# A change to a kernel

A Trainium2 kernel in raw Bass. Each change is traced through the code before it is run; then its result is given, and at the end why.

## The inputs

From the reference program:

~~~python
kernel_name = 'mk_lm_tower_d2_tok_ids768_r4_334291'
~~~

The reference program's inputs, by name, type and shape:

~~~text
x: int32 [2, 1024]
L0_tok_basin_coords: float32 [32000, 64]
L0_tok_proj_w: float32 [192, 64]
L0_tok_norm_w: float32 [192]
L0_attn_Wq: float32 [192, 12, 16]
L0_attn_bq: float32 [12, 16]
L0_attn_Wk: float32 [192, 12, 16]
L0_attn_bk: float32 [12, 16]
L0_attn_Wv: float32 [192, 12, 16]
L0_attn_bv: float32 [12, 16]
L0_attn_Wo: float32 [12, 16, 192]
L0_attn_bo: float32 [192]
L0_ffn_Ws: float32 [192, 8]
L0_ffn_bs: float32 [8]
L0_ffn_W1: float32 [8, 192, 768]
L0_ffn_b1: float32 [8, 768]
L0_ffn_W2: float32 [8, 768, 192]
L0_ffn_b2: float32 [8, 192]
L1_attn_W_in: float32 [192, 768]
L1_attn_b_in: float32 [768]
L1_attn_conv_w: float32 [384, 1, 4]
L1_attn_conv_b: float32 [384]
L1_attn_W_x: float32 [384, 32]
L1_attn_b_x: float32 [32]
L1_attn_W_dt: float32 [384, 384]
L1_attn_b_dt: float32 [384]
L1_attn_W_out: float32 [384, 192]
L1_attn_b_out: float32 [192]
L1_ffn_ln1_g: float32 [192]
L1_ffn_ln1_b: float32 [192]
L1_ffn_in_w: float32 [576, 192]
L1_ffn_in_b: float32 [576]
L1_ffn_out_w: float32 [192, 192]
L1_ffn_out_b: float32 [192]
L1_ffn_mlp_w1: float32 [192, 768]
L1_ffn_mlp_b1: float32 [768]
L1_ffn_mlp_w2: float32 [768, 192]
L1_ffn_mlp_b2: float32 [192]
L1_ffn_ln2_g: float32 [192]
L1_ffn_ln2_b: float32 [192]
L1_ffn_gate_w: float32 [4, 192]
L1_ffn_gate_b: float32 [4]
L1_ffn_exp_w1: float32 [4, 192, 768]
L1_ffn_exp_b1: float32 [4, 768]
L1_ffn_exp_w2: float32 [4, 768, 192]
L1_ffn_exp_b2: float32 [4, 192]
~~~

## The kernel

This version passes the check below. Parts that the changes do not touch are left out, as marked.

~~~python
from contextlib import ExitStack
import concourse.bass as bass
from concourse import mybir
F32 = mybir.dt.float32
BF16 = mybir.dt.bfloat16
F16 = mybir.dt.float16
I32 = mybir.dt.int32
ALU = mybir.AluOpType
ACT = mybir.ActivationFunctionType
AX = mybir.AxisListType.X
P = 128
B, S, D = 2, 1024, 192
T = B * S
DC, DH = 2, 96
G = 512
NG = T // G
NB = T // P
VOCAB, BASIN = 32000, 64
HEADS, HD = 12, 16
NH = B * HEADS
NO = 34
TERMS = 6
KA = TERMS * HD
KM = KA + 3
FF, FC = 768, 6
E0, E1 = 8, 4
TOPK = (1, 2)
R = 256
NT = [(T * k - E) // R + E for k, E in zip(TOPK, (E0, E1))]
DI, IC = 384, 3
NS = 8
C96 = {}
for _n in ("bq0", "bk0", "ln1_g", "ln1_b", "bq1", "bk1", "ln2_g", "ln2_b"):
    C96[_n] = 2 * len(C96)
N96 = 2 * len(C96)
C128 = {"b_in": 0, "conv_b": 3, "conv_w": 6, "mlp_b1": 18}
N128 = 24
ROW = {"bv0": 0, "bv1": D, "bo0": 2 * D, "bo1": 3 * D, "b_out": 4 * D, "mlp_b2": 5 * D, "norm_w": 6 * D, "bs": 7 * D, "gb": 7 * D + E0}
NROW = 7 * D + E0 + E1
RECURRING = [
    "counted", "slots_ready", "tile_experts", "xt_evac", "tile_turned", "y_evac", "y_stored0", "y_stored1", "combined",
    "b2_added", "b2_weighted", "bo_added", "cxT_ready", "cx_turned", "k_taken", "max_whole", "exp_router", "gates", "gates_rows",
    "gates_turned", "kq_0", "kq_1", "kq_2", "kq_3", "ln_done", "ln_dve", "ln_root", "ln_scaled", "ln_turned",
    "ln_var", "lo_d", "lo_p", "logits", "max_part", "max_split",  "max_turned", "mlp_added",
    "mlp_b2_added", "mlp_down", "mlp_gcol", "mlp_gelu", "mlp_up", "mlp_w0", "mlp_w1", "mlp_v0", "mlp_v1", "mrow_0", "mrow_1", "mrow_2",
    "mrow_3", "norm_done", "rc_ready", "o_evac", "o_turned", "pv_done", "qk_evac", "qk_hi", "qk_lo",
    "qk_mid", "qk_projected", "qk_rest", "qk_stored00", "qk_stored01", "qk_stored10", "qk_stored11", "router_dve", "shifted", "sk_done", "sq_done", "v_evac", "v_hi",
# ... lines 48 to 54 stand in the diff
    def __call__(self, ins):
        self.n += 1
        ins.then_inc(self.sem, 1)
        self.eng.wait_ge(self.sem, self.base + self.n)
def build(nc, A, out, stop):
    ctx = ExitStack()
    with ctx:
        def sb(name, shape, dt):
            return ctx.enter_context(nc.sbuf_tensor(name, shape, dt))
        sems = {}
        def sem(name):
            if name not in sems:
                sems[name] = ctx.enter_context(nc.semaphore(name))
            return sems[name]
        for name in RECURRING:
            sem(name)
        numbers = [sems[name].num for name in RECURRING]
        assert numbers == list(range(numbers[0], numbers[0] + len(numbers)))
        def clear(k):
            def wait(eng):
                eng.wait_ge(sem("cleared"), k)
            return dict(sp=lambda e: e.sem_clear(range(numbers[0], numbers[-1] + 1)).then_inc(sem("cleared"), 1),
                        pe=wait, act=wait, dve=wait, pool=wait)
        def dram(name, shape, dt):
            return nc.dram_tensor(name, shape, dt, kind="Internal").ap()
        ps = [ctx.enter_context(nc.psum_tensor(f"bank{i}", [P, 512], F32)) for i in range(0)]
        PS = ctx.enter_context(nc.psum_tensor("PS", [P, 8, 512], F32))
        H = sb("H", [P, NB, D], F32)
        XN = sb("XN", [DH, DC, T], F32)
        c96 = sb("c96", [DH, N96], F32)
        c128 = sb("c128", [P, N128], F32)
        rows = sb("rows", [P, NROW], F32)
        ident = sb("ident", [P, P], F32)
        zrow = sb("zrow", [P, D], F32)
        epsc = sb("epsc", [P, 2], F32)
        projT = sb("projT", [BASIN, D], F32)
        wqkv = [sb(f"wqkv{l}", [DH, DC, 3 * D], F32) for l in range(2)]
        wo = [sb(f"wo{l}", [DH, DC, D], F32) for l in range(2)]
        wr = [sb(f"wr{l}", [DH, DC, E], F32) for l, E in enumerate((E0, E1))]
        b2 = [sb(f"b2{l}", [E, D], F32) for l, E in enumerate((E0, E1))]
        join = sb("join", [P, NO], F32)
        upper = sb("upper", [P, P], F32)
        ones = sb("ones", [P, P], F32)
        smask = sb("smask", [P, 2, P], F32)
        iota = sb("iota", [P, max(NT)], F32)
        order = sb("order", [P, E0], F32)
        w_in = sb("w_in", [DH, DC, DI + NS], F32)
        w_x = sb("w_x", [P, IC, 72], F32)
        b_x = sb("b_x", [72, 1], F32)
        b_z = sb("b_z", [NS, 1], F32)
        w_out = sb("w_out", [NS, D], F32)
        ssum = sb("ssum", [P, 2, NS], F32)
        ARENA = 37700
        arena = sb("arena", [P, ARENA], F32)
        cur = [0]
        def at(shape, dt, reset=None):
            if reset is not None:
                cur[0] = reset
            n = 1
            for s in shape[1:]:
                n *= s
            words = n if dt in (F32, I32) else (n + 1) // 2
            o = cur[0]
            cur[0] += words
            assert cur[0] <= ARENA, (cur[0], ARENA)
            v = arena[0:shape[0], o:o + words]
            if dt != F32:
                v = v.bitcast(dt)
            if len(shape) > 2:
                names = "abcdef"[:len(shape) - 1]
                v = v.rearrange(f"p ({' '.join(names)}) -> p {' '.join(names)}", **{k: s for k, s in zip(names, shape[1:])})
            return v
        idx_in = at([P, NB], I32, 0)
        idx_f = at([P, NB], F32)
        idx_w = at([P, NB], F32)
        idx = at([P, NB], I32)
        emb = at([P, NB, BASIN], F32)
        embT = at([BASIN, T], F32)
        sq_e = at([P, D], F32)
        ms_e = at([P, NB], F32)
# ... lines 135 to 142 left out
        KQ = [[at([KM, S], BF16) for _ in range(4)] for _ in range(2)]
# ... lines 144 to 148 left out
        OS = at([P, 2, S], F32)
# ... lines 150 to 153 left out
        W1s = at([DH, 2, DC, FF], F32, 4096)
# ... lines 155 to 157 left out
        GC = at([P, 2, NB], F32)
# ... lines 159 to 177 left out
        XTT = at([DH, 2, DC, R], F32)
# ... lines 179 to 184 left out
        XC = at([P, IC, B, S + 3], F32, 4096)
        XV = at([P, IC, T], F32)
        XS = at([P, IC, T], F32)
# ... lines 188 to 191 left out
        REP = [at([P, S], F32) for _ in range(4)]
        UU = at([P, S], F32)
        HH = at([P, S], F32)
# ... lines 195 to 198 left out
        CXT = at([DH, DC, T], F32, mark)
        PR = at([P, 8, S], F32, mark)
        LO = at([P, 8, S], F16)
        parts = at([DH, 2, 3, DC, T], BF16, mark)
        QK = [[dram(f"{n}parts{l}", [NH, 3, HD, S], BF16) for n in "kq"] for l in range(2)]
# ... lines 204 to 208 left out
            s = sem("phase_left")
# ... lines 210 to 213 left out
        LOADS = [(c96[:, :], A["c96"]), (c128[:, :], A["c128"]), (rows[:, :], A["rows"]),
# ... lines 215 to 227 left out
        def embed_dve(v):
# ... lines 229 to 233 left out
            c(v.tensor_scalar(idx_w[:, :], idx_in[:, :], 0.0, float(VOCAB), ALU.is_lt, ALU.mult))
            c(v.tensor_tensor(idx_f[:, :], idx_in[:, :], idx_w[:, :], ALU.add))
            v.tensor_scalar(idx[:, :], idx_f[:, :], 0.0, float(VOCAB - 1), ALU.max, ALU.min).then_inc(sem("idx_ready"), 1)
            consts_loaded(v)
            for g in range(NG):
# ... lines 239 to 246 left out
            for b in range(NB):
                last = v.scalar_tensor_tensor(H[:, b, :], H[:, b, :], rr_e[:, b:b + 1], rows[:, o:o + D], ALU.mult, ALU.mult)
# ... lines 249 to 253 left out
        def embed_pe(pe):
            consts_loaded(pe)
            for g in range(NG):
# ... lines 257 to 267 left out
        def embed_act(act):
# ... lines 269 to 273 left out
            act.activation(rr_e[:, :], ms_e[:, :], ACT.Sqrt, bias=epsc[:, 1:2], scale=1.0 / D).then_inc(sem("rms_root"), 1)
        def ln_dve(v, n):
# ... lines 276 to 284 left out
            for b in range(NB):
                v.tensor_scalar(XT[:, b, :], H[:, b, :], MV[:, b, 0:1], RI[:, b:b + 1], ALU.subtract, ALU.mult)\
                 .then_inc(sem("ln_scaled"), 1)
        def ln_act(act, n, gain=None, bias=None):
            act.wait_ge(sem("ln_var"), 1)
            act.activation(RS[:, :], MV[:, :, 1], ACT.Sqrt, bias=epsc[:, 0:1]).then_inc(sem("ln_root"), 1)
            for j in range(NG * DC):
                g, k = j // DC, j % DC
                act.wait_ge(sem("ln_turned"), j + 1)
                dst, src = XN[:, k, g * G:(g + 1) * G], PS[0:DH, j, :]
                if gain is None:
                    ins = act.activation(dst, src, ACT.Copy)
                else:
                    ins = act.activation(dst, src, ACT.Identity, scale=c96[:, C96[gain] + k:C96[gain] + k + 1],
                                         bias=c96[:, C96[bias] + k:C96[bias] + k + 1])
                ins.then_inc(sem("ln_done"), 1)
        def ln_pe(pe, n):
            for j in range(NG * DC):
                g, k = j // DC, j % DC
                for q in range(4):
                    b = 4 * g + q
                    pe.wait_ge(sem("ln_scaled"), b + 1)
                    last = pe.transpose(PS[0:DH, j, q * P:(q + 1) * P], XT[:, b, k * DH:(k + 1) * DH], ident[:, :])
                last.then_inc(sem("ln_turned"), 1)
        NJ = 4 * NG
        def job(j):
            return 2 * (j // 8) + j % 2, j // 2 % 2, j // 4 % 2
        def qkv_pe(pe, l, n):
            for j in range(NJ):
                g, qk, ch = job(j)
                pe.wait_ge(sem("ln_done"), max(2 * g + 2, min(j, 3) + 1))
                if j >= 4:
                    pe.wait_ge(sem("qk_evac"), j - 3)
                col = (1 - qk) * D + ch * DH
                for k in range(DC):
# ... lines 320 to 322 left out
            for b in range(NB):
                if b >= 4:
                    pe.wait_ge(sem("v_evac"), b - 3)
                for k in range(DC):
# ... lines 327 to 329 left out
        def qkv_dve(v, l):
            for j in range(NJ + 1):
                if j < NJ:
                    g, qk, ch = job(j)
# ... lines 334 to 336 left out
                    o = C96[("bk", "bq")[qk] + str(l)] + ch
                    v.tensor_scalar(q32[:, j % 4, :], PS[0:DH, j % 4, :], c96[:, o:o + 1], (1.0, HD ** -0.5)[qk],
                                    ALU.add, ALU.mult).then_inc(sem("qk_evac"), 1)
# ... lines 340 to 344 left out
            for b in range(NB):
# ... lines 346 to 349 left out
                v.tensor_tensor(v32[:, b % 4, :], PS[:, 4 + b % 4, 0:D], rows[:, o:o + D], ALU.add).then_inc(sem("v_evac"), 1)
        def part(j, n):
            g, qk, ch = job(j)
            return parts[:, qk, n, ch, g * G:(g + 1) * G]
# ... lines 354 to 368 left out
        def qkv_pool(pool, l):
            pool.wait_ge(sem("ln_scaled"), NB)
# ... lines 371 to 387 left out
            for b in range(NB):
                last = pool.tensor_tensor(H[:, b, :], H[:, b, :], rows[:, o:o + D], ALU.add)
            last.then_inc(sem("bo_added"), 1)
        def qkv_sp(sp, l):
            for b in range(B):
                for ch in range(DC):
                    sp.wait_ge(sem("qk_lo"), 4 * (2 * b + ch + 1))
                    h0 = b * HEADS + 6 * ch
                    for qk in range(2):
                        for n in range(3):
                            sp.dma_start(QK[l][qk][h0:h0 + 6, n], parts[:, qk, n, ch, b * S:(b + 1) * S])\
                              .then_inc(sem(f"qk_stored{b}{ch}"), 16)
# ... lines 400 to 402 left out
        LO_AT = {"p": slice(0, 768), "d": slice(768, S)}
        LO_LAST = {"p": slice(0, 384), "d": slice(384, S)}
# ... lines 405 to 415 left out
        def turn_cx(pe, j):
            g, k = j // DC, j % DC
# ... lines 418 to 503 left out
        def copy_cx(act, j):
            g, k = j // DC, j % DC
# ... lines 506 to 562 left out
        def attn_dve(v, l):
# ... lines 564 to 594 left out
            def normalise(i, pair):
# ... lines 596 to 600 left out
                v.tensor_tensor(cx_at(i, pair).rearrange("p k (h d) -> p k h d", h=2), OT[:, :, 0:32].rearrange("p k (h d) -> p k h d", h=2),
                                RC[:, :, :].unsqueeze(3).broadcast_to([P, 8, 2, HD]), ALU.mult).then_inc(sem("norm_done"), 1)
# ... lines 603 to 629 left out
        def attn_sp(sp, l):
            def load(i, h):
                for qk in range(2):
# ... lines 633 to 636 left out
                    row = 0
                    for n in range(3):
                        t = 3 - n
                        a = src[n:n + 1].broadcast_to([t, HD, S]) if qk else src[0:t]
                        sp.dma_start(KQ[qk][h % 4][row:row + t * HD, :], a).then_inc(sem(f"kq_{h % 4}"), 16)
                        row += t * HD
# ... lines 643 to 664 left out
        def wo_pe(pe, l):
            pe.wait_ge(sem("norm_done"), NH // 2)
            for j in range(4, NG * DC):
                turn_cx(pe, j)
            for b in range(NB):
# ... lines 670 to 673 left out
                for k in range(DC):
                    last = pe.matmul(PS[:, CX_BANK[b % 8], 0:D], CXT[:, k, b * P:(b + 1) * P], wo[l][:, k, :], start=k == 0, stop=k == 1)
                last.then_inc(sem("wo_projected"), 1)
        def wo_act(act, l):
            for j in range(4, NG * DC):
                copy_cx(act, j)
        def wo_dve(v, l):
            v.wait_ge(sem("bo_added"), 1)
            for b in range(NB):
                v.wait_ge(sem("wo_projected"), b + 1)
                v.tensor_tensor(H[:, b, :], PS[:, CX_BANK[b % 8], 0:D], H[:, b, :], ALU.add).then_inc(sem("wo_added"), 1)
        def router_pe(pe, l, n):
            E = (E0, E1)[l]
            pe.wait_ge(sem("ln_done"), NG * DC)
            for b in range(NB):
                for k in range(DC):
# ... lines 690 to 705 left out
        def router_act(act, l):
# ... lines 707 to 711 left out
            for g in range(NG):
# ... lines 713 to 715 left out
        def router_dve(v, l):
# ... lines 717 to 723 left out
            def largest(m, out_sel):
                c(v.tensor_reduce(m, lg, AX, ALU.max))
                c(v.tensor_tensor(out_sel, lg, wide(m), ALU.is_equal))
                c(v.tensor_tensor(out_sel, out_sel, rank, ALU.mult))
# ... lines 728 to 731 left out
            c(v.tensor_tensor(lg, PS[:, 0, 0:NB * E].rearrange("p (b e) -> p b e", e=E),
                              rows[:, o:o + E].unsqueeze(1).broadcast_to([P, NB, E]), ALU.add))
# ... lines 734 to 736 left out
            else:
                c(v.scalar_tensor_tensor(lg, sel[:, 0], -3.0e38, lg, ALU.mult, ALU.add))
# ... lines 739 to 746 left out
            c(v.tensor_tensor_scan(INC[:, :], smask[:, l, :], CNT[:, :], 0.0, ALU.mult, ALU.add))
            c(v.tensor_scalar(TI[:, te], inc[:, :, KB - 1], float(R - 1), None, ALU.add))
            c(v.tensor_scalar(TI[:, te], TI[:, te], 8, None, ALU.logical_shift_right))
            c(v.tensor_copy(TF[:, te], TI[:, te]))
            c(v.tensor_tensor_scan(TINC[:, te], ones[:, te], TF[:, te], 0.0, ALU.mult, ALU.add))
            c(v.tensor_tensor(TB[:, te], TINC[:, te], TF[:, te], ALU.subtract))
            c(v.tensor_scalar(TB[:, te], TB[:, te], float(R), None, ALU.mult))
            c(v.tensor_tensor(inc, inc, cnt, ALU.subtract))
            c(v.tensor_tensor(inc, inc, TB[:, te].unsqueeze(2).broadcast_to([P, E, KB]), ALU.add))
            c(v.tensor_tensor(pos, PS[:, 1, 0:P].rearrange(eb, e=E), inc, ALU.add))
            c(v.tensor_tensor(pos, pos, SELF[:, :].rearrange(eb, e=E), ALU.mult))
            c(v.tensor_reduce(SLF[:, 0:KB], POS[:, :].rearrange("p (e b) -> p b e", e=E), AX, ALU.add))
# ... lines 759 to 762 left out
            c(v.tensor_reduce(TEF[:, 0:nt], GE[:, 0:nt, te], AX, ALU.add))
            v.tensor_scalar(TE[:, 0:nt], TEF[:, 0:nt], float(E - 1), None, ALU.min).then_inc(sem("tile_experts"), 1)
            v.wait_ge(sem("exp_router"), 1)
            if l == 0:
                c(v.tensor_reduce(t2[:, :], ex, AX, ALU.add))
                c(v.reciprocal(GK[:, 0, :], t2[:, :]))
                v.tensor_tensor(gt, sel[:, 0], wide(GK[:, 0, :]), ALU.mult).then_inc(sem("gates"), 1)
            else:
                c(v.tensor_scalar(t1[:, :], t2[:, :], 1.0, None, ALU.add))
                c(v.reciprocal(GK[:, 0, :], t1[:, :]))
                c(v.tensor_tensor(GK[:, 1, :], t2[:, :], GK[:, 0, :], ALU.mult))
                c(v.tensor_tensor(ex, sel[:, 1], wide(GK[:, 1, :]), ALU.mult))
                c(v.tensor_tensor(l2, sel[:, 0], wide(GK[:, 0, :]), ALU.mult))
                v.tensor_tensor(gt, ex, l2, ALU.add).then_inc(sem("gates"), 1)
            for b in range(NB):
                v.wait_ge(sem("b2_weighted"), b + 1)
                v.tensor_tensor(H[:, b, :], PS[:, 5 + b % 3, 0:D], H[:, b, :], ALU.add).then_inc(sem("b2_added"), 1)
# ... lines 780 to 844 left out
        def moe_pe(pe, l):
            def turn(i, x):
# ... lines 847 to 850 left out
                for k in range(DC):
# ... lines 852 to 854 left out
            def up(i, x):
# ... lines 856 to 858 left out
                for f in range(FC):
# ... lines 860 to 862 left out
                    for k in range(DC):
# ... lines 864 to 875 left out
            pe.wait_ge(sem("gates_rows"), NG)
# ... lines 877 to 887 left out
        def moe_act(act, l, gain=None, bias=None):
            def evac(i, x):
# ... lines 890 to 893 left out
                dst, src = XTT[:, s, :, :], PS[0:DH, s, :].rearrange("p (k n) -> p k n", k=DC)
                if gain is None:
                    ins = act.activation(dst, src, ACT.Copy)
                else:
                    for k in range(DC):
                        ins = act.activation(dst[:, k, :], src[:, k, :], ACT.Identity, scale=c96[:, C96[gain] + k:C96[gain] + k + 1],
                                             bias=c96[:, C96[bias] + k:C96[bias] + k + 1])
                ins.then_inc(sem("xt_evac"), 1)
            def gelu(i, x):
# ... lines 903 to 905 left out
                for f in range(FC):
                    act.wait_ge(sem("mlp_up"), 12 * i + 6 * x + f + 1)
                    act.activation(HT[:, s, f, 0:R], PS[:, 2 + (6 * x + f) % 4, 0:R], ACT.Gelu, bias=B1s[:, s, f:f + 1])\
# ... lines 909 to 933 left out
        def combine_dve(v, l):
            for n in range(TOPK[l] * NB):
# ... lines 936 to 939 left out
                v.scalar_tensor_tensor(H[:, b, :], YGT[:, n, :], GK[:, k, b:b + 1], H[:, b, :], ALU.mult, ALU.add).then_inc(sem("combined"), 1)
# ... lines 941 to 954 left out
                sp.dma_start(W1s[:, s, :, :].rearrange("p k n -> p (k n)"), of(w1)).then_inc(sem(f"mlp_w{s}"), 16)
                sp.dma_start(W2s[:, s, :, :].rearrange("p k n -> p (k n)"), of(w2)).then_inc(sem(f"mlp_w{s}"), 16)
                sp.dma_start(B1s[:, s, :], of(bb1)).then_inc(sem(f"mlp_w{s}"), 16)
            for e in range(min(E, 2)):
                load(0, e)
            if E > 2:
                def body(i):
                    for e in range(2):
                        sp.wait_ge(sem("mlp_down"), 32 * i + 16 * (e + 1))
                        load(i, e + 2)
                if E > 4:
                    with sp.Fori(0, E // 2 - 1) as i:
                        body(i)
                else:
                    body(0)
        def mlp_pe(pe, nm, E):
            def up(i, m):
                s, g = m // 4 % 2, m % 4
                if g == 0:
                    pe.wait_ge(sem(f"mlp_w{s}"), 48 * i + 48 * (m // 8 + 1))
                for f in range(FC):
                    n = 6 * m + f
                    if not (isinstance(i, int) and 48 * i + n < 4):
                        pe.wait_ge(sem("mlp_gelu"), 48 * i + n - 3)
                    for k in range(DC):
                        last = pe.matmul(PS[:, n % 4, :], W1s[:, s, k, f * P:(f + 1) * P], XN[:, k, g * G:(g + 1) * G],
                                         start=k == 0, stop=k == 1)
                    last.then_inc(sem("mlp_up"), 1)
            def down(i, m):
                s, g = m // 4 % 2, m % 4
                pe.wait_ge(sem("mlp_gelu"), 48 * i + 6 * (m + 1))
                for q in range(4):
                    n = 4 * m + q
                    if not (isinstance(i, int) and 32 * i + n < 4):
                        pe.wait_ge(sem("mlp_added"), 32 * i + n - 3)
                    for f in range(FC):
                        last = pe.matmul(PS[:, 4 + q, 0:D], HT[:, m % 2, f, q * P:(q + 1) * P], W2s[:, s, f, :],
                                         start=f == 0, stop=f == FC - 1)
                    last.then_inc(sem("mlp_down"), 1)
            up(0, 0)
            def body(i, n, lastb):
                for m in range(n):
                    if not (lastb and m == n - 1):
                        up(i, m + 1)
                    down(i, m)
            mlp_steps(pe, E, body)
        def mlp_act(act, nm, E):
            def body(i, n, lastb):
                for m in range(n):
                    s = m // 4 % 2
                    if not (isinstance(i, int) and 8 * i + m < 2):
                        act.wait_ge(sem("mlp_down"), 32 * i + 4 * (m - 1))
                    for f in range(FC):
                        act.wait_ge(sem("mlp_up"), 48 * i + 6 * m + f + 1)
                        act.activation(HT[:, m % 2, f, :], PS[:, (6 * m + f) % 4, :], ACT.Gelu, bias=B1s[:, s, f:f + 1])\
                           .then_inc(sem("mlp_gelu"), 1)
            mlp_steps(act, E, body)
        def mlp_dve(v, nm, E):
            def body(i, n, lastb):
                for m in range(n):
                    e, g = m // 4, m % 4
                    if g == 0 and E > 1:
                        if not (isinstance(i, int) and 2 * i + e < 2):
                            v.wait_ge(sem("mlp_added"), 32 * i + 16 * e - 16)
                        if isinstance(i, int):
                            src = GT[:, :, 2 * i + e:2 * i + e + 1]
                        else:
                            src = GT[:, :, bass.ds(2 * i + e, 1)]
                        v.tensor_copy(GC[:, e % 2, :].unsqueeze(2), src).then_inc(sem("mlp_gcol"), 1)
                        v.wait_ge(sem("mlp_gcol"), 2 * i + e + 1)
                    for q in range(4):
                        b = 4 * g + q
                        v.wait_ge(sem("mlp_down"), 32 * i + 4 * m + q + 1)
                        if not (isinstance(i, int) and 2 * i + e == 0):
                            v.wait_ge(sem("mlp_added"), 32 * i + 4 * m + q - 15)
                        if E > 1:
                            ins = v.scalar_tensor_tensor(H[:, b, :], PS[:, 4 + q, 0:D], GC[:, e % 2, b:b + 1], H[:, b, :], ALU.mult, ALU.add)
                        else:
                            ins = v.tensor_tensor(H[:, b, :], PS[:, 4 + q, 0:D], H[:, b, :], ALU.add)
                        ins.then_inc(sem("mlp_added"), 1)
            if E == 1:
                v.wait_ge(sem("mlp_b2_added"), 1)
            mlp_steps(v, E, body)
        def add_row(pool, row, name):
            o = ROW[row]
            pool.tensor_tensor(H[:, :, :], H[:, :, :], rows[:, o:o + D].unsqueeze(1).broadcast_to([P, NB, D]), ALU.add)\
                .then_inc(sem(name), 1)
        SCAN = dram("scan_rows", [4, B, NS, S], F32)
        def mamba_pe(pe):
            n = 0
            for g in range(NG):
                for c in range(IC + 1):
                    M = P if c < IC else NS
                    if n >= 4:
                        pe.wait_ge(sem("xz_evac"), n - 3)
                    for k in range(DC):
                        last = pe.matmul(PS[0:M, n % 4, :], w_in[:, k, c * P:c * P + M], XN[:, k, g * G:(g + 1) * G],
                                         start=k == 0, stop=k == 1)
                    last.then_inc(sem("xz_projected"), 1)
                    n += 1
            for g in range(NG):
                pe.wait_ge(sem("silu_done"), 3 * B if g >= 2 else 3)
                for k in range(IC):
                    last = pe.matmul(PS[0:72, 4 + g, :], w_x[:, k, :], XS[:, k, g * G:(g + 1) * G], start=k == 0, stop=k == IC - 1)
                last.then_inc(sem("dbc_projected"), 1)
            pe.wait_ge(sem("weighted_states"), 1)
            for g in range(NG):
                pe.matmul(PS[0:NS, g, :], ssum[:, g // 2, :], UU[:, g % 2 * G:(g % 2 + 1) * G], start=True, stop=True)\
                  .then_inc(sem("ys_summed"), 1)
            for b in range(NB):
                pe.wait_ge(sem("ys_gated"), b // 4 + 1)
                if b >= 4:
                    pe.wait_ge(sem("mamba_added"), b - 3)
                pe.matmul(PS[:, 4 + b % 4, 0:D], YG[:, b * P:(b + 1) * P], w_out[:, :], start=True, stop=True)\
                  .then_inc(sem("mamba_projected"), 1)
        def mamba_act(act):
            n = 0
            act.wait_ge(sem("pads_zeroed"), 1)
            for g in range(NG):
                b, o = g // 2, g % 2 * G
                for c in range(IC + 1):
                    act.wait_ge(sem("xz_projected"), n + 1)
                    if c < IC:
                        ins = act.activation(XC[:, c, b, 3 + o:3 + o + G], PS[:, n % 4, :], ACT.Identity,
                                             bias=c128[:, C128["b_in"] + c:C128["b_in"] + c + 1])
                    else:
                        ins = act.activation(ZT[:, g * G:(g + 1) * G], PS[0:NS, n % 4, :], ACT.Identity, bias=b_z[:, 0:1])
                    ins.then_inc(sem("xz_evac"), 1)
                    n += 1
            for b in range(B):
                for c in range(IC):
                    act.wait_ge(sem("conv_done"), 3 * b + c + 1)
                    act.activation(XS[:, c, b * S:(b + 1) * S], XV[:, c, b * S:(b + 1) * S], ACT.Silu).then_inc(sem("silu_done"), 1)
            act.activation(ZS[:, :], ZT[:, :], ACT.Silu).then_inc(sem("z_silu"), 1)
            act.wait_ge(sem("dbc_evac"), NG)
            act.activation(RT[0:NS, :], RT[0:NS, :], ACT.Sigmoid, scale=-1.0).then_inc(sem("decay_ready"), 1)
        def mamba_sp(sp):
            sp.wait_ge(sem("silu_done"), 4)
            for b in range(B):
                sp.dma_start(SCAN[3, b], XS[0:NS, 0, b * S:(b + 1) * S]).then_inc(sem("scan_stored"), 16)
            sp.wait_ge(sem("decay_ready"), 1)
            for q in range(3):
                for b in range(B):
                    sp.dma_start(SCAN[q, b], RT[32 * q:32 * q + NS, b * S:(b + 1) * S]).then_inc(sem("scan_stored"), 16)
            sp.wait_ge(sem("scan_stored"), 16 * 8)
            for q in range(4):
                for b in range(B):
                    src = SCAN[q, b]
                    if q < 3:
                        src = src.unsqueeze(0).broadcast_to([NS, NS, S])
                    else:
                        src = src.unsqueeze(1).broadcast_to([NS, NS, S])
                    sp.dma_start(REP[q][b * 64:(b + 1) * 64, :], src).then_inc(sem("scan_loaded"), 16)
        def mamba_dve(v):
            v.memset(XC[:, :, :, 0:3], 0.0).then_inc(sem("pads_zeroed"), 1)
            c = Chain(v, sem("mamba_dve"))
            w = lambda j, ch: c128[:, C128["conv_w"] + 3 * j + ch:C128["conv_w"] + 3 * j + ch + 1]
            for b in range(B):
                v.wait_ge(sem("xz_evac"), 8 * (b + 1))
                for j in range(4):
                    for ch in range(IC):
                        o, x = XV[:, ch, b * S:(b + 1) * S], XC[:, ch, b, j:j + S]
                        if j == 0:
                            cb = C128["conv_b"] + ch
                            ins = v.tensor_scalar(o, x, w(j, ch), c128[:, cb:cb + 1], ALU.mult, ALU.add)
                        else:
                            ins = v.scalar_tensor_tensor(o, x, w(j, ch), o, ALU.mult, ALU.add)
                        if j == 3:
                            ins.then_inc(sem("conv_done"), 1)
                        elif ch == IC - 1:
                            c(ins)
            for g in range(NG):
                v.wait_ge(sem("dbc_projected"), g + 1)
                v.tensor_scalar(RT[:, g * G:(g + 1) * G], PS[0:72, 4 + g, :], b_x[:, 0:1], None, ALU.add).then_inc(sem("dbc_evac"), 1)
            v.wait_ge(sem("scan_loaded"), 16 * 8)
            c(v.tensor_tensor(UU[:, :], REP[1][:, :], REP[3][:, :], ALU.mult))
            c(v.tensor_tensor_scan(HH[:, :], REP[0][:, :], UU[:, :], 0.0, ALU.mult, ALU.add))
            v.tensor_tensor(UU[:, :], HH[:, :], REP[2][:, :], ALU.mult).then_inc(sem("weighted_states"), 1)
            v.wait_ge(sem("z_silu"), 1)
            for g in range(NG):
                v.wait_ge(sem("ys_summed"), g + 1)
                v.tensor_tensor(YG[:, g * G:(g + 1) * G], PS[0:NS, g, :], ZS[:, g * G:(g + 1) * G], ALU.mult).then_inc(sem("ys_gated"), 1)
            v.wait_ge(sem("b_out_added"), 1)
            for b in range(NB):
                v.wait_ge(sem("mamba_projected"), b + 1)
                v.tensor_tensor(H[:, b, :], PS[:, 4 + b % 4, 0:D], H[:, b, :], ALU.add).then_inc(sem("mamba_added"), 1)
        def store_sp(sp):
            sp.wait_ge(sem("phase_left"), 5 * nphase[0])
            sp.dma_start(out.rearrange("(b p) d -> p b d", p=P), H[:, :, :]).then_inc(sem("stored"), 16)
            sp.wait_ge(sem("stored"), 16)
        def plan(name, eng, st):
            k = 0
            for n, ph in enumerate(PHASES):
                if name in ph:
                    ph[name](eng)
                if n < len(PHASES) - 1 and n in NOBAR:
                    eng.drain()
                else:
                    k += 1
                    barrier(eng, k)
            nphase[0] = k
        H_KEPT = dram("h_kept", [P, NB * D], F32)
        HK = at([P, NB, D], F32, 20000)
        def keep_sp(sp):
            sp.dma_start(H_KEPT, H[:, :, :].rearrange("p b d -> p (b d)")).then_inc(sem("h_kept"), 16)
            sp.wait_ge(sem("h_kept"), 16)
        def norm_dve(v):
            c = Chain(v, sem("norm_in_place"))
            for b in range(NB):
                last = v.bn_stats(ST[:, b, :], H[:, b, :])
            c(last)
            for b in range(NB):
                last = v.bn_aggr(MV[:, b, :], ST[:, b, :])
            last.then_inc(sem("norm_var"), 1)
            v.wait_ge(sem("norm_root"), 1)
            c(v.reciprocal(RI[:, :], RS[:, :]))
            v.wait_ge(sem("h_kept"), 16)
            for b in range(NB):
                v.tensor_scalar(H[:, b, :], H[:, b, :], MV[:, b, 0:1], RI[:, b:b + 1], ALU.subtract, ALU.mult)
        def norm_act(act):
            act.wait_ge(sem("norm_var"), 1)
            act.activation(RS[:, :], MV[:, :, 1], ACT.Sqrt, bias=epsc[:, 0:1]).then_inc(sem("norm_root"), 1)
        def last_sp(sp):
            sp.dma_start(HK[:, :, :].rearrange("p b d -> p (b d)"), H_KEPT).then_inc(sem("h_back"), 16)
        def last_dve(v):
            v.wait_ge(sem("h_back"), 16)
            v.tensor_tensor(H[:, :, :], H[:, :, :], HK[:, :, :], ALU.add)
        def turn_pe(pe):
            for j in range(NG * DC):
                g, k = j // DC, j % DC
                for q in range(4):
                    b = 4 * g + q
                    last = pe.transpose(PS[0:DH, j, q * P:(q + 1) * P], H[:, b, k * DH:(k + 1) * DH], ident[:, :])
                last.then_inc(sem("x_turned"), 1)
        def turn_act(act):
            for j in range(NG * DC):
                g, k = j // DC, j % DC
                act.wait_ge(sem("x_turned"), j + 1)
                act.activation(XN[:, k, g * G:(g + 1) * G], PS[0:DH, j, :], ACT.Copy)
        def ln(n, gain=None, bias=None):
            return dict(pe=lambda e: ln_pe(e, n), act=lambda e: ln_act(e, n, gain, bias), dve=lambda e: ln_dve(e, n))
        def router(l, n):
            return dict(pe=lambda e: router_pe(e, l, n), act=lambda e: router_act(e, l), dve=lambda e: router_dve(e, l),
                        pool=lambda e: router_pool(e, l))
        def experts(l, nm, gain=None, bias=None):
            return [dict(pe=lambda e: moe_pe(e, l), act=lambda e: moe_act(e, l, gain, bias), dve=lambda e: moe_dve(e, l),
                         pool=lambda e: moe_pool(e, l), sp=lambda e: moe_sp(e, l, [A[f"{nm}_{k}"] for k in ("w1", "w2", "b1")])),
                    dict(pool=lambda e: combine_pool(e, l), dve=lambda e: combine_dve(e, l))]
        def attention(l, n=0, gain=None, bias=None):
            return [
                ln(n, gain, bias),
                dict(pe=lambda e: qkv_pe(e, l, n), act=lambda e: qkv_act(e, l), dve=lambda e: qkv_dve(e, l),
                     pool=lambda e: qkv_pool(e, l), sp=lambda e: qkv_sp(e, l)),
                dict(pe=lambda e: attn_pe(e, l), act=lambda e: attn_act(e, l), dve=lambda e: attn_dve(e, l),
                     pool=lambda e: attn_pool(e, l), sp=lambda e: attn_sp(e, l)),
                dict(pe=lambda e: wo_pe(e, l), act=lambda e: wo_act(e, l), dve=lambda e: wo_dve(e, l)),
            ]
        PHASES = [
            dict(sp=embed_sp, dve=embed_dve, pool=embed_pool, pe=embed_pe, act=embed_act),
            *attention(0),
            clear(1), ln(1), router(0, 1),
            *experts(0, "moe0"),
            clear(2), ln(2),
            dict(pe=mamba_pe, act=mamba_act, sp=mamba_sp, dve=mamba_dve, pool=lambda e: add_row(e, "b_out", "b_out_added")),
            clear(3), dict(sp=keep_sp, dve=norm_dve, act=norm_act), *attention(1, 3, "ln1_g", "ln1_b"),
            clear(4), dict(pe=turn_pe, act=turn_act),
            dict(pe=lambda e: mlp_pe(e, "mlp", 1), act=lambda e: mlp_act(e, "mlp", 1), dve=lambda e: mlp_dve(e, "mlp", 1),
                 pool=lambda e: add_row(e, "mlp_b2", "mlp_b2_added"),
                 sp=lambda e: mlp_sp(e, "mlp", 1, [A[f"mlp_{k}"] for k in ("w1", "w2", "b1")])),
            clear(5), ln(4, "ln2_g", "ln2_b"), router(1, 4),
            *experts(1, "moe1", "ln2_g", "ln2_b"),
            dict(sp=last_sp, dve=last_dve),
        ][:stop]
        @block.sync
        def _(sp):
            plan("sp", sp, None)
            store_sp(sp)
        @block.gpsimd
        def _(pool):
            plan("pool", pool, None)
        @block.scalar
        def _(act):
            plan("act", act, None)
        @block.tensor
        def _(pe):
            plan("pe", pe, None)
        @block.vector
        def _(v):
            plan("dve", v, None)
def kernel(**inputs):
    import numpy as np
    import concourse.bacc as bacc
    from concourse.bass_utils import run_bass_kernel_spmd as run
    w = {k: np.asarray(v) for k, v in inputs.items()}
    def chunk(a, n):
        return np.ascontiguousarray(a.reshape(-1, n, a.shape[-1]).transpose(1, 0, 2))
    def col(a, n):
        return a.reshape(-1, n).T
    v96 = {"bq0": w["L0_attn_bq"], "bk0": w["L0_attn_bk"], "ln1_g": w["L1_ffn_ln1_g"], "ln1_b": w["L1_ffn_ln1_b"],
           "bq1": w["L1_ffn_in_b"][0:D], "bk1": w["L1_ffn_in_b"][D:2 * D], "ln2_g": w["L1_ffn_ln2_g"], "ln2_b": w["L1_ffn_ln2_b"]}
    v128 = [w["L1_attn_b_in"][0:DI], w["L1_attn_conv_b"], np.ascontiguousarray(w["L1_attn_conv_w"][:, 0, :].T), w["L1_ffn_mlp_b1"]]
    row = np.concatenate([w["L0_attn_bv"].reshape(-1), w["L1_ffn_in_b"][2 * D:], w["L0_attn_bo"], w["L1_ffn_out_b"],
                          w["L1_attn_b_out"], w["L1_ffn_mlp_b2"], w["L0_tok_norm_w"], w["L0_ffn_bs"], w["L1_ffn_gate_b"]])
    arrays = {
        "x": np.ascontiguousarray(w["x"].reshape(NB, P).T),
        "coords": w["L0_tok_basin_coords"],
        "c96": np.ascontiguousarray(np.concatenate([col(v96[k], DH) for k in C96], 1)),
        "c128": np.ascontiguousarray(np.concatenate([col(v, P) for v in v128], 1)),
        "rows": np.ascontiguousarray(np.broadcast_to(row, (P, NROW))),
        "ident": np.eye(P, dtype=np.float32),
        "projT": np.ascontiguousarray(w["L0_tok_proj_w"].T),
        "wqkv0": chunk(np.concatenate([w[f"L0_attn_W{n}"].reshape(D, D) for n in "qkv"], 1), DH),
        "wo0": chunk(w["L0_attn_Wo"].reshape(D, D), DH),
        "wqkv1": chunk(np.ascontiguousarray(w["L1_ffn_in_w"].T), DH),
        "wo1": chunk(np.ascontiguousarray(w["L1_ffn_out_w"].T), DH),
    }
    def experts(nm, w1, b1, w2):
        E = w1.shape[0]
        arrays[f"{nm}_w1"] = np.ascontiguousarray(w1.reshape(E, DC, DH, FF).transpose(0, 2, 1, 3).reshape(E, DH, DC * FF))
        arrays[f"{nm}_w2"] = np.ascontiguousarray(w2.reshape(E, FC, P, D).transpose(0, 2, 1, 3).reshape(E, P, FC * D))
        arrays[f"{nm}_b1"] = np.ascontiguousarray(b1.reshape(E, FC, P).transpose(0, 2, 1))
    experts("moe0", w["L0_ffn_W1"], w["L0_ffn_b1"], w["L0_ffn_W2"])
    experts("moe1", w["L1_ffn_exp_w1"], w["L1_ffn_exp_b1"], w["L1_ffn_exp_w2"])
    experts("mlp", w["L1_ffn_mlp_w1"][None], w["L1_ffn_mlp_b1"][None], w["L1_ffn_mlp_w2"][None])
    arrays["wr0"] = chunk(w["L0_ffn_Ws"], DH)
    arrays["wr1"] = chunk(np.ascontiguousarray(w["L1_ffn_gate_w"].T), DH)
    arrays["b20"] = w["L0_ffn_b2"]
    arrays["b21"] = w["L1_ffn_exp_b2"]
    join = np.zeros((P, NO), np.float32)
    for n in range(32):
        join[n, n] = join[32 + n, n] = 1.0
    join[64, 32] = join[80, 33] = 1.0
    arrays["join"] = join
    arrays["upper"] = np.triu(np.ones((P, P), np.float32), 1)
    arrays["ones"] = np.ones((P, P), np.float32)
    smask = np.ones((P, 2, P), np.float32)
    for l, E in enumerate((E0, E1)):
        smask[:, l, ::P // E] = 0.0
    arrays["smask"] = smask
    arrays["iota"] = np.ascontiguousarray(np.broadcast_to(np.arange(max(NT), dtype=np.float32), (P, max(NT))))
    arrays["order"] = np.ascontiguousarray(np.broadcast_to(np.arange(E0, 0, -1, dtype=np.float32), (P, E0)))
    arrays["w_in"] = chunk(w["L1_attn_W_in"][:, 0:DI + NS], DH)
    w_x = np.zeros((DI, 72), np.float32)
    b_x = np.zeros((72, 1), np.float32)
    w_x[:, 0:NS] = w["L1_attn_W_dt"][:, 0:NS]
    b_x[0:NS, 0] = w["L1_attn_b_dt"][0:NS]
    for q in range(2):
        w_x[:, 32 * (q + 1):32 * (q + 1) + NS] = w["L1_attn_W_x"][:, (2 + q) * NS:(3 + q) * NS]
        b_x[32 * (q + 1):32 * (q + 1) + NS, 0] = w["L1_attn_b_x"][(2 + q) * NS:(3 + q) * NS]
    arrays["w_x"] = chunk(w_x, P)
    arrays["b_x"] = b_x
# ... lines 1306 to 1317 left out
    return y.reshape(B, S, D)
~~~

## The check

Each version is built for the chip and then run in the instruction-level simulator with its race detector on. The run must end, and the outputs must be finite and agree with the reference within bounds. A version can fail by a data race, a semaphore race, a deadlock, NaN or inf, wrong values, a read of memory that it has not written, or a refusal by the build. The simulator fills memory that was never written with NaN and refuses most reads of bytes that still belong to an earlier tile.

## Change 1, to the kernel above

~~~diff
--- before.py
+++ after.py
@@ -48,7 +48,7 @@
     "v_lo", "v_projected", "vs_ready", "vs_zeroed", "wo_added", "wo_projected",
 ]
 STOP=None
-NOBAR = {0,1,2,3,14,15,16,17,6}
+NOBAR = {0,1,2,3,14,15,16,17,6,7,8,11}
 class Chain:
     def __init__(self, eng, sem, base=0):
         self.eng, self.sem, self.base, self.n = eng, sem, base, 0
~~~

### Trace

1. The diff has one hunk. `NOBAR` gains 7, 8 and 11. It touches no buffer, bank, shape or index directly. In `plan`, after a phase whose number is in the set, each engine runs `eng.drain()` instead of `barrier(eng, k)`.

2. Numbering `PHASES`: 0 embed; 1 to 4 attention(0) (ln, qkv, attn, wo); 5 `clear(1)`; 6 `ln(1)`; 7 `router(0, 1)`; 8 the moe dict; 9 combine; 10 `clear(2)`; 11 `ln(2)`; 12 mamba; 13 `clear(3)`; 14 keep and norm. So three barriers go: router to moe, moe to combine, and ln(2) to mamba. Those around every clear stay: 9 and 10 before and after `clear(2)`, 12 and 13 around `clear(3)`.

3. Does the barrier count still agree? `k += 1` runs only for barriered phases, identically on all five engines, because the loop covers every phase whether or not the engine has work. `store_sp` waits for `5 * nphase[0]`, and `nphase[0] = k` is set by the sp plan just before it. The count falls by three everywhere, so no engine is left waiting for a missing arrival.

4. Do the clears still sit behind all users? `clear(2)` is phase 10 and phase 9 keeps its barrier, so router, moe and combine finish first. `clear(3)` follows the barrier of phase 12. Between clears, the printed names in phases 11 and 12 (`ln_*` against `xz_*`, `conv_done`, `silu_done`) are distinct, so ln and mamba do not share a count. No semaphore fault shows.

5. Router to moe (7): the printed `moe_pe` has `pe.wait_ge(sem("gates_rows"), NG)`, but the first waits of `moe_sp`, `moe_pool` and `moe_dve` are left out. `W1s` starts at arena word 4096, and whether the loads into it wait for `XT` or router buffers cannot be seen. Left open.

6. Moe to combine (8): `combine_dve` reads `YGT`, filled by `combine_pool`, and writes H. Names such as `y_stored0` and `b2_added` exist, but the lines that would wait on them are left out. `router_dve` adds to H on the same DVE queue, before a drain. Also open.

7. Ln to mamba (11), PE side. `ln_pe` issues for j = 0..7 four transposes each into `PS[0:DH, j, ...]`, incrementing `ln_turned` to 8. PE then drains, which covers its own work only, and enters `mamba_pe`. At g=0, c=0, n=0 the guard `if n >= 4` is false. The first instruction is `pe.matmul(PS[0:M, n % 4, :], w_in..., XN[:, k, g * G:(g + 1) * G], ...)`, with bank 0 and XN columns 0..511.

8. Who writes those XN bytes? `ln_act`: for j it waits `ln_turned >= j + 1` and writes `XN[:, k, g * G:(g + 1) * G]` from bank j, then increments `ln_done`. Is there a PE wait on `ln_done` in `mamba_pe`? Its waits are `xz_evac`, `silu_done`, `weighted_states`, `ys_gated` and `mamba_added`; none is `ln_done`. By contrast `qkv_pe` and `router_pe` wait on `ln_done`, which suits their already barrier-free neighbours.

9. Does something else order it for later trips? At n=4 (g=1, c=0) PE waits `xz_evac >= 1`. That increment comes from `mamba_act`, behind all of `ln_act` on the ACT queue, so g=1 has a chain. For n=0..3, covering c=0..3 of g=0, nothing does. The last transpose of j=7 needs only `ln_scaled >= 16`; no ACT progress is required by PE at all.

10. The same four matmuls write banks 0..3 without waiting for ACT's reads of `PS[0:DH, 0..3, :]`. So XN is read unordered with its write, and the banks are overwritten unordered with their evacuation. The Trainium skill says the engines run independently and synchronise only through semaphores, and that a TensorE write with a ScalarE access to one bank and quadrant is a collision. A local drain closes neither.

11. DVE side: `v.memset(XC[:, :, :, 0:3], 0.0)` at word 4096 onward comes without waiting for `ln_pe` to read `XT`. The address of `XT` is in left-out lines, so this is only a possible second overlap.

12. Weighing: the printed fault is the missing order between `ln_act` and `mamba_pe` on XN and PSUM banks 0..3, unordered on any schedule and visible to the race detector. XN was written in earlier phases, so stale finite data rather than NaN would be read. Any overlap at 7 or 8 would most likely be a data race as well. A data race is forecast.

Verdict before the run: it fails with a data race (chance of passing: 3 in 100).

### Result

The version failed with a data race.

~~~text
RaceCondition: Single-core race (core 0)
WRITE(H) without proper synchronization with prior op READ(H) which is DVE instruction #1039, but this WRITE is only synchronized with DVE instructions through #1038.
Prior Instruction I-11363 : DVE BNStats wait:S[phase_left]>=20 out=[dt.float32@arena_set+3072:[[37700, 128], [1, 6]]] in=[dt.float32@H_set:[[3072, 128], [1, 192]]] 
Current Instruction I-1697 :  PL TensorTensor out=[dt.float32@H_set:[[3072, 128], [1, 3072]]] in=[dt.float32@H_set:[[3072, 128], [1, 3072]], dt.float32@rows_set+768:[[1356, 128], [0, 16], [1, 192]]] op=AluOpType.add  update:S[b_out_added]++1
~~~

## Trying a fix

The message sets the current Pool write of H, which increments `b_out_added`, against the prior DVE BNStats #1039; the write is ordered only through DVE #1038. The wait for `phase_left` at 20 follows the fourth kept barrier, phase 10, so this BNStats belongs to `ln(2)`. Pool has no work in phase 11. With 11 in `NOBAR` its own drain lets `add_row` begin while DVE reads H. Pool must wait for `ln_scaled` at NB, as `qkv_pool` does, since the sixteenth scaling is DVE's last H read. Steps 7 to 10 found the same slip on PE: `mamba_pe` must wait for `ln_done` at 8 for XN and the banks. Step 11's possible overlap with `XT` cannot be checked in the printed lines, so as a precaution DVE waits for `ln_turned` at 8. Waits keep 11 barrier-free.

~~~diff
--- before.py
+++ after.py
@@ -1041,5 +1041,9 @@
                 .then_inc(sem(name), 1)
         SCAN = dram("scan_rows", [4, B, NS, S], F32)
+        def mamba_pool(pool):
+            pool.wait_ge(sem("ln_scaled"), NB)
+            add_row(pool, "b_out", "b_out_added")
         def mamba_pe(pe):
+            pe.wait_ge(sem("ln_done"), NG * DC)
             n = 0
             for g in range(NG):
@@ -1107,4 +1111,5 @@
                     sp.dma_start(REP[q][b * 64:(b + 1) * 64, :], src).then_inc(sem("scan_loaded"), 16)
         def mamba_dve(v):
+            v.wait_ge(sem("ln_turned"), NG * DC)
             v.memset(XC[:, :, :, 0:3], 0.0).then_inc(sem("pads_zeroed"), 1)
             c = Chain(v, sem("mamba_dve"))
@@ -1216,5 +1221,5 @@
             *experts(0, "moe0"),
             clear(2), ln(2),
-            dict(pe=mamba_pe, act=mamba_act, sp=mamba_sp, dve=mamba_dve, pool=lambda e: add_row(e, "b_out", "b_out_added")),
+            dict(pe=mamba_pe, act=mamba_act, sp=mamba_sp, dve=mamba_dve, pool=mamba_pool),
             clear(3), dict(sp=keep_sp, dve=norm_dve, act=norm_act), *attention(1, 3, "ln1_g", "ln1_b"),
             clear(4), dict(pe=turn_pe, act=turn_act),
~~~

The three counts start from zero after `clear(2)` and reach 16, 8 and 8 inside `ln(2)`, which needs nothing from mamba, so the waits should end. Pool then follows every H read, PE every evacuation and DVE every transpose. ACT reaches its first mamba write through `pads_zeroed` and `xz_projected`. The left-out waits at 7 and 8 remain a risk, though the reported run had already passed the barrier after combine. A pass is likely. Chance of passing: 88 in 100.

The patched version passed the check.

The pass bears out the forecast: with 7, 8 and 11 still in `NOBAR`, no further fault shows in the check; it was not run on a chip. The Pool wait cures the reported race. The PE and DVE waits were not tested alone, and the DVE one rests on the left-out address of `XT`. The PE wait orders more than its fault needs: `ln_done` at 4 would cover the trips n=0..3 and banks 0..3, since from n=4 on PE waits for `xz_evac`, which ACT raises only after all eight copies.

## Why change 1 failed

A drain orders only the engine's own work, so an engine idle in one phase may start the next at once. Before the change, the barrier after phase 11 kept Pool's write of H behind every DVE read. The Trainium skill says engines run in parallel and meet only through semaphores, so on a chip layer norm could take H with the bias already added. Not run on a chip.

The trace in hindsight. The forecast of a data race was right, but by another pair: the trace ended at "the missing order between `ln_act` and `mamba_pe`" and never followed the Pool entry of phase 12. Steps 7, 8 and 10 hold and decided it, except that the "four matmuls" of step 10 are four trips of two matmuls each. That fault is in the printed code, though the message does not report it; the patched version closes it with a wait for `ln_done` at 8 before the first matmul.

Step 9 is right that PE has no wait behind the XN copies for n=0..3, but likely false in "no ACT progress is required by PE at all": `ln_scaled` needs RI, which likely comes from the Sqrt in `ln_act`.

Steps 5 and 6 left 7 and 8 open. The patched version keeps both barriers out and passed, so no fault shows there in the check; the lines that would say why are left out. Step 11's possible overlap with `XT` stays unsettled here, because the address of `XT` is in left-out lines.

To carry over. When a phase barrier is replaced by a per-engine drain, take every engine of the next phase, above all one idle in the phase before. For each buffer or bank that it shares with other engines' work since the last barrier, or with a DMA not yet waited for, find the chain of waits that orders its writes after their reads and writes, and its reads after their writes, and in a PSUM bank its reads after other engines' reads too.
